# A change to a kernel

A Trainium2 kernel in Tile. Each change is traced through the code before it is run; then its result is given, and at the end why.

## The inputs

The reference program's inputs, by name, type and shape:

~~~text
L0_attn_x: float32 [8, 1024, 256]
L0_attn_mem_W: float32 [256, 256]
L0_attn_mem_b: float32 [256]
L0_attn_P: float32 [10, 256]
L0_attn_Wi: float32 [256, 256]
L0_attn_bi: float32 [256]
L0_attn_Wl1: float32 [256, 256]
L0_attn_bl1: float32 [256]
L0_attn_Wl2: float32 [256, 256]
L0_attn_bl2: float32 [256]
L0_attn_Wo: float32 [256, 256]
L0_attn_bo: float32 [256]
L0_attn_fgate: float32 [1]
L0_attn_lrate: float32 [1]
L0_attn_Wg: float32 [256, 512]
L0_attn_bg: float32 [256]
L0_attn_W1: float32 [1024, 256]
L0_attn_b1: float32 [1024]
L0_attn_W2: float32 [256, 1024]
L0_attn_b2: float32 [256]
L0_attn_g1: float32 [256]
L0_attn_be1: float32 [256]
L0_attn_g2: float32 [256]
L0_attn_be2: float32 [256]
L0_attn_g3: float32 [256]
L0_attn_be3: float32 [256]
L0_ffn_gate_weight: float32 [8, 256]
L0_ffn_ln_gamma: float32 [256]
L0_ffn_ln_beta: float32 [256]
L0_ffn_wi: float32 [8, 256, 1024]
L0_ffn_wo: float32 [8, 1024, 256]
L0_ffn_conf_w1: float32 [128, 256]
L0_ffn_conf_b1: float32 [128]
L0_ffn_conf_w2: float32 [1, 128]
L0_ffn_conf_b2: float32 [1]
L0_ffn_comp_w: float32 [1, 256]
L0_ffn_comp_b: float32 [1]
L1_attn_W_qkv: float32 [768, 256]
L1_attn_W_out: float32 [256, 256]
L1_attn_b_out: float32 [256]
L1_ffn_wg: float32 [256, 8]
L1_ffn_w1: float32 [8, 256, 1024]
L1_ffn_b1: float32 [8, 1024]
L1_ffn_w2: float32 [8, 1024, 256]
L1_ffn_b2: float32 [8, 256]
~~~

## The kernel

This version passes the check below.

~~~python
from contextlib import ExitStack
import concourse.bass as bass
import concourse.tile as tile
from concourse import mybir
from concourse.masks import make_identity
from concourse._compat import with_exitstack
F32 = mybir.dt.float32
I32 = mybir.dt.int32
AF = mybir.ActivationFunctionType
ALU = mybir.AluOpType
AX = mybir.AxisListType
PSUM = bass.MemoryType.PSUM
DRAM = bass.MemoryType.DRAM
B, S, H = 8, 1024, 256
NTOK = B * S
P = 128
NT = NTOK // P
TG = 4
GT = TG * P
NG = NTOK // GT
GB = S // GT
HC = H // P
FF = 1024
FC = FF // P
WIN = 16
HALO = 32
SLOTS = 10
NE = 8
CAP0 = 2 * NTOK // NE // 4
CAP1 = NTOK // NE
EPS = 1e-5
EPS_ATT = 1e-6
EPS_NORM = 1e-12
NEG = -1e30
COLS = {}
_at = 0
for _n, _w in (("bi", HC), ("bl1", HC), ("bl2", HC), ("mem_b", HC), ("bo", HC), ("bg", HC),
               ("g1", HC), ("be1", HC), ("g2", HC), ("be2", HC), ("b1", FC)):
    COLS[_n] = (_at, _w)
    _at += _w
NCOL = _at
ROWS = ("g2", "be2", "b2", "g3", "be3", "gamma", "beta", "b_out")
def _rows(ap):
    return ap.rearrange("(j p) c -> p j c", p=P)
@with_exitstack
def sandwich_kernel(ctx: ExitStack, tc: tile.TileContext, a, out: bass.AP):
    nc = tc.nc
    const = ctx.enter_context(tc.tile_pool(name="const", bufs=1))
    res = ctx.enter_context(tc.tile_pool(name="res", bufs=NG + 2))
    keep = ctx.enter_context(tc.tile_pool(name="keep", bufs=1))
    small = ctx.enter_context(tc.tile_pool(name="small", bufs=4))
    dram = ctx.enter_context(tc.tile_pool(name="dram", bufs=1, space=DRAM))
    x1T_d = dram.tile([NG * P, HC * GT], F32, name="x1T_d")
    tok_d = dram.tile([NTOK, H], F32, name="tok_d")
    eo0_d = dram.tile([NE * CAP0, H], F32, name="eo0_d")
    xt_d = dram.tile([NTOK, H], F32, name="xt_d")
    eo1_d = dram.tile([NE * CAP1, H], F32, name="eo1_d")
    ident = const.tile([P, P], F32, name="ident")
    make_identity(nc, ident)
    ones = const.tile([P, P], F32, name="ones")
    nc.vector.memset(ones, 1.0)
    tri = const.tile([P, P], F32, name="tri")
    nc.gpsimd.affine_select(out=tri, in_=ones, pattern=[[1, P]], compare_op=ALU.is_gt,
                            fill=0.0, base=0, channel_multiplier=-1)
    mhalf = const.tile([P, TG], F32, name="mhalf")
    nc.vector.memset(mhalf, -0.5)
    mask = const.tile([P, HALO + P], F32, name="mask")
    nc.vector.memset(mask, 0.0)
    nc.gpsimd.affine_select(out=mask, in_=mask, pattern=[[1, HALO + P]], compare_op=ALU.is_ge,
                            fill=NEG, base=-(HALO - WIN), channel_multiplier=-1)
    nc.gpsimd.affine_select(out=mask, in_=mask, pattern=[[-1, HALO + P]], compare_op=ALU.is_ge,
                            fill=NEG, base=HALO, channel_multiplier=1)
    cols = const.tile([P, NCOL], F32, name="cols")
    nc.sync.dma_start(cols, a["cols"])
    rows = const.tile([P, len(ROWS), H], F32, name="rows")
    nc.scalar.dma_start(rows.rearrange("p r c -> p (r c)"),
                        a["rows"].rearrange("r c -> (r c)").partition_broadcast(P))
    scal = const.tile([P, 2], F32, name="scal")
    nc.sync.dma_start(scal, a["scal"].partition_broadcast(P))
    def col(name, i):
        at, _ = COLS[name]
        return cols[:, at + i : at + i + 1]
    def row(name):
        return rows[:, ROWS.index(name), :]
    def row4(name):
        return row(name).unsqueeze(1).to_broadcast([P, TG, H])
    bb = const.tile([P, H], F32, name="bb")
    nc.vector.tensor_add(bb, row("be2"), row("b2"))
    nbg = const.tile([P, HC], F32, name="nbg")
    nc.vector.tensor_scalar(nbg, cols[:, COLS["bg"][0] : COLS["bg"][0] + HC], -1.0, None, ALU.mult)
    desc = const.tile([P, NE], F32, name="desc")
    nc.gpsimd.iota(desc, pattern=[[-1, NE]], base=NE, channel_multiplier=0,
                   allow_small_or_imprecise_dtypes=True)
    iota_p = const.tile([P, P], F32, name="iota_p")
    nc.gpsimd.iota(iota_p, pattern=[[1, P]], base=0, channel_multiplier=0,
                   allow_small_or_imprecise_dtypes=True)
    tokid = const.tile([P, NT], F32, name="tokid")
    nc.gpsimd.iota(tokid, pattern=[[P, NT]], base=1, channel_multiplier=1,
                   allow_small_or_imprecise_dtypes=True)
    run = const.tile([P, NE, NT], F32, name="run")
    nc.vector.memset(run, 1.0)
    nc.vector.memset(run[:, :, 0:1], 0.0)
    lg = keep.tile([P, NT, NE], F32, name="lg")
    mr = keep.tile([P, NT, 2], F32, name="mr")
    def rsqrt(dst, src, n):
        nc.gpsimd.tensor_tensor(dst, src, mhalf[:, :n], ALU.pow)
    def ln_stats(views, tag):
        n = len(views)
        st = small.tile([P, n, 6], F32, tag=f"st{n}", name=f"st_{tag}")
        mv = small.tile([P, n, 2], F32, tag=f"mv_{tag}", name=f"mv_{tag}")
        ve = small.tile([P, n], F32, tag=f"ve{n}", name=f"ve_{tag}")
        rs = small.tile([P, n], F32, tag=f"rs_{tag}", name=f"rs_{tag}")
        for i, v in enumerate(views):
            nc.vector.bn_stats(st[:, i, :], v)
            nc.vector.bn_aggr(mv[:, i, :], st[:, i, :])
        nc.vector.tensor_scalar(ve, mv[:, :, 1], EPS, None, ALU.add)
        rsqrt(rs, ve, n)
        return mv, rs
    def ln_apply(dst, src, mv, rs, i):
        nc.vector.tensor_scalar(dst, src, mv[:, i, 0:1], rs[:, i : i + 1], ALU.subtract, ALU.mult)
    def layernorm(dst, src, tag):
        n = dst.shape[1]
        mv, rs = ln_stats([src[:, i, :] for i in range(n)], tag)
        for i in range(n):
            ln_apply(dst[:, i, :], src[:, i, :], mv, rs, i)
        return mv, rs
    def to_features(ps, src, evac, n=TG):
        for c in range(HC):
            t = ps.tile([P, n * P], F32, tag="tp", name="tp")
            for j in range(n):
                nc.tensor.transpose(t[:, j * P : (j + 1) * P], src[:, j, c * P : (c + 1) * P], ident)
            evac(c, t)
    def linear(ps, w, k_in, n_out, evac, n=GT):
        for o in range(n_out):
            t = ps.tile([P, n], F32, tag="mm", name="mm")
            for k, v in enumerate(k_in):
                nc.tensor.matmul(t, w[:, k, o * P : (o + 1) * P], v, start=(k == 0),
                                 stop=(k == len(k_in) - 1))
            evac(o, t)
    def load_w(pool, name, k, eng=None):
        w = pool.tile([P, k, a[name].shape[-1]], F32, name=f"w_{name}")
        (eng or nc.sync).dma_start(w, a[name].rearrange("(k p) o -> p k o", p=P))
        return w
    hddT = {}
    with ExitStack() as ph:
        wp = ph.enter_context(tc.tile_pool(name="w1", bufs=1))
        wi_ = load_w(wp, "WiT", HC, nc.scalar)
        wl1 = load_w(wp, "Wl1T", HC, nc.scalar)
        wl2 = load_w(wp, "Wl2T", HC, nc.scalar)
        wmem = load_w(keep, "memWT", HC, nc.scalar)
        grad = wp.tile([P, HC, H], F32, name="grad")
        efull = [wp.tile([P, 2 * P], F32, name=f"efull{i}") for i in range(4)]
        for e in efull:
            nc.gpsimd.memset(e[:, 0 : P - HALO], 0.0)
        p1 = ph.enter_context(tc.tile_pool(name="p1", bufs=1))
        p2 = ph.enter_context(tc.tile_pool(name="p2", bufs=2))
        p3 = ph.enter_context(tc.tile_pool(name="p3", bufs=3))
        ps2 = ph.enter_context(tc.tile_pool(name="ps2", bufs=2, space=PSUM))
        psm = ph.enter_context(tc.tile_pool(name="psm", bufs=3, space=PSUM))
        psg = ph.enter_context(tc.tile_pool(name="psg", bufs=1, space=PSUM))
        def memory_chain(src, n, hdst):
            N = n * P
            knT = p1.tile([P, HC, N], F32, tag="knT", name="knT")
            to_features(ps2, src, lambda c, t: nc.vector.tensor_copy(knT[:, c, :], t), n)
            kpT = p2.tile([P, HC, N], F32, tag="kpT", name="kpT")
            linear(psm, wi_, [knT[:, k, :] for k in range(HC)], HC,
                   lambda o, t: nc.scalar.activation(kpT[:, o, :], t, AF.Identity, bias=col("bi", o)), N)
            h1T = p1.tile([P, HC, N], F32, tag="h1T", name="h1T")
            linear(psm, wl1, [kpT[:, k, :] for k in range(HC)], HC,
                   lambda o, t: nc.scalar.activation(h1T[:, o, :], t, AF.Silu, bias=col("bl1", o)), N)
            linear(psm, wl2, [h1T[:, k, :] for k in range(HC)], HC,
                   lambda o, t: nc.scalar.activation(hdst[:, o, :], t, AF.Silu, bias=col("bl2", o)), N)
            dT = p1.tile([P, HC, N], F32, tag="dT", name="dT")
            linear(psm, wmem, [hdst[:, k, :] for k in range(HC)], HC,
                   lambda o, t: nc.vector.scalar_tensor_tensor(dT[:, o, :], t, col("mem_b", o), kpT[:, o, :],
                                                               ALU.add, ALU.subtract), N)
            return dT
        def to_tokens(srcT, n, tag):
            dst = p1.tile([P, n, H], F32, tag=tag, name=tag)
            for j0 in range(0, n, 2):
                m = min(2, n - j0)
                t = ps2.tile([P, m, H], F32, tag="tp", name="tp")
                for j in range(m):
                    for c in range(HC):
                        nc.tensor.transpose(t[:, j, c * P : (c + 1) * P],
                                            srcT[:, c, (j0 + j) * P : (j0 + j + 1) * P], ident)
                nc.scalar.copy(dst[:, j0 : j0 + m, :], t)
            return dst
        def accumulate(dtok, htok, n, k, first):
            g = psg.tile([P, HC, H], F32, tag="g", name="g")
            for j in range(HC):
                for i in range(n):
                    nc.tensor.matmul(g[:, j, :], htok[:k, i, j * P : (j + 1) * P], dtok[:k, i, :],
                                     start=(i == 0), stop=(i == n - 1))
            if first:
                nc.vector.tensor_copy(grad, g)
            else:
                nc.vector.tensor_add(grad, grad, g)
        pt = p1.tile([P, 1, H], F32, tag="pt", name="pt")
        nc.gpsimd.memset(pt, 0.0)
        nc.sync.dma_start(pt[:SLOTS, 0, :], a["P"])
        psq = p1.tile([P, H], F32, tag="psq", name="psq")
        pss = small.tile([P, 1], F32, tag="pss", name="pss")
        nc.scalar.activation(psq, pt[:, 0, :], AF.Square, accum_out=pss)
        psc = small.tile([P, 1], F32, tag="psc", name="psc")
        nc.vector.tensor_scalar(psc, pss, EPS_NORM * EPS_NORM, None, ALU.max)
        prn = small.tile([P, 1], F32, tag="prn", name="prn")
        rsqrt(prn, psc, 1)
        pkn = p1.tile([P, 1, H], F32, tag="pkn", name="pkn")
        nc.vector.tensor_scalar(pkn[:, 0, :], pt[:, 0, :], prn, None, ALU.mult)
        hP = p1.tile([P, HC, P], F32, tag="hP", name="hP")
        dP = memory_chain(pkn, 1, hP)
        dPt = to_tokens(dP, 1, "dtok")
        hPt = to_tokens(hP, 1, "htok")
        dPs = p1.tile([P, 1, H], F32, tag="dPs", name="dPs")
        nc.vector.tensor_scalar(dPs, dPt, float(B), None, ALU.mult)
        accumulate(dPs, hPt, 1, SLOTS, True)
        xn_prev = xnT_prev = None
        for g in range(NG):
            start = g % GB == 0
            xg = p2.tile([P, TG, H], F32, tag="xg", name="xg")
            nc.sync.dma_start(xg, _rows(a["x"][g * GT : (g + 1) * GT, :]))
            xn = p3.tile([P, TG, H], F32, tag="xn", name="xn")
            mv, rs = layernorm(xn, xg, "in")
            xnT = p2.tile([P, HC, HALO + GT], F32, tag="xnT", name="xnT")
            to_features(ps2, xn, lambda c, t: nc.scalar.copy(xnT[:, c, HALO:], t))
            if not start:
                nc.gpsimd.tensor_copy(xnT[:, :, :HALO], xnT_prev[:, :, GT:])
            ss = small.tile([P, TG], F32, tag="ss", name="ss")
            nc.vector.scalar_tensor_tensor(ss, mv[:, :, 1], float(H), rs, ALU.mult, ALU.mult)
            nc.vector.tensor_tensor(ss, ss, rs, ALU.mult)
            nc.vector.tensor_scalar(ss, ss, EPS_NORM * EPS_NORM, None, ALU.max)
            rn = small.tile([P, TG], F32, tag="rn", name="rn")
            rsqrt(rn, ss, TG)
            kn = p1.tile([P, TG, H], F32, tag="kn", name="kn")
            for j in range(TG):
                nc.vector.tensor_scalar(kn[:, j, :], xn[:, j, :], rn[:, j : j + 1], None, ALU.mult)
            hd = res.tile([P, HC, GT], F32, tag="res", name=f"hddT{g}")
            hddT[g] = hd
            dT = memory_chain(kn, TG, hd)
            yn = p2.tile([P, TG, H], F32, tag="yn", name="yn")
            for j in range(TG):
                first = start and j == 0
                off = HALO if first else 0
                q = HALO + j * P
                sp = ps2.tile([P, HALO + P], F32, tag="sc", name="sc")
                for c in range(HC):
                    nc.tensor.matmul(sp[:, off:], xnT[:, c, q : q + P],
                                     xnT[:, c, q - HALO + off : q + P], start=(c == 0), stop=(c == HC - 1))
                sm = p2.tile([P, HALO + P], F32, tag="sm", name="sm")
                nc.vector.scalar_tensor_tensor(sm[:, off:], sp[:, off:], float(H) ** -0.5, mask[:, off:],
                                               ALU.mult, ALU.add)
                nmx = small.tile([P, 1], F32, tag="nmx", name="nmx")
                nc.vector.tensor_reduce(nmx, sm[:, off:], AX.X, ALU.max, negate=True)
                ef = efull[(g * TG + j) % 4]
                den = small.tile([P, 1], F32, tag="den", name="den")
                nc.scalar.activation(ef[:, P - HALO + off :], sm[:, off:], AF.Exp, bias=nmx, accum_out=den)
                rd = small.tile([P, 1], F32, tag="rd", name="rd")
                nc.vector.reciprocal(rd, den)
                lo = 1 if first else 0
                te = ps2.tile([P, 2, P], F32, tag="tp", name="te")
                for h in range(lo, 2):
                    nc.tensor.transpose(te[:, h, :], ef[:, h * P : (h + 1) * P], ident)
                eT = p2.tile([P, 2, P], F32, tag="eT", name="eT")
                nc.vector.tensor_copy(eT[:, lo:, :], te[:, lo:, :])
                av = ps2.tile([P, H], F32, tag="sc", name="av")
                nc.tensor.matmul(av, eT[:, 1, :], xn[:, j, :], start=True, stop=first)
                if not first:
                    kprev = xn[:, j - 1, :] if j else xn_prev[:, TG - 1, :]
                    nc.tensor.matmul(av, eT[:, 0, :], kprev, start=False, stop=True)
                nc.vector.scalar_tensor_tensor(yn[:, j, :], av, rd, xn[:, j, :], ALU.mult, ALU.add)
            layernorm(yn, yn, "at")
            x1T = p2.tile([P, HC, GT], F32, tag="x1T", name="x1T")
            to_features(ps2, yn, lambda c, t: nc.vector.tensor_scalar(
                x1T[:, c, :], t, col("g1", c), col("be1", c), ALU.mult, ALU.add))
            nc.sync.dma_start(x1T_d[g * P : (g + 1) * P, :], x1T.rearrange("p c n -> p (c n)"))
            dtok = to_tokens(dT, TG, "dtok")
            htok = to_tokens(hd, TG, "htok")
            accumulate(dtok, htok, TG, P, False)
            xn_prev, xnT_prev = xn, xnT
        sc2 = small.tile([P, 2], F32, tag="sc2", name="sc2")
        nc.vector.tensor_scalar(sc2[:, 0:1], scal[:, 0:1], -1.0, 1.0, ALU.mult, ALU.add)
        nc.vector.tensor_scalar(sc2[:, 1:2], scal[:, 1:2], 2.0 / (B * (S + SLOTS) * H), None, ALU.mult)
        wnew = keep.tile([P, HC, H], F32, name="wnew")
        nc.vector.tensor_scalar(wnew, wmem, sc2[:, 0:1], None, ALU.mult)
        nc.vector.scalar_tensor_tensor(wnew, grad, sc2[:, 1:2], wnew, ALU.mult, ALU.add)
    xr = {}
    with ExitStack() as ph:
        wp = ph.enter_context(tc.tile_pool(name="w2", bufs=1))
        wo_ = load_w(wp, "WoT", HC, nc.scalar)
        wg_ = load_w(wp, "WgT", 2 * HC, nc.scalar)
        w1_ = load_w(wp, "W1T", HC, nc.scalar)
        w2_ = load_w(wp, "W2T", FC, nc.scalar)
        gw = load_w(wp, "gwT", HC, nc.scalar)
        p1 = ph.enter_context(tc.tile_pool(name="q1", bufs=1))
        p2 = ph.enter_context(tc.tile_pool(name="q2", bufs=2))
        pf = ph.enter_context(tc.tile_pool(name="qf", bufs=FC + 4))
        ps2 = ph.enter_context(tc.tile_pool(name="qs2", bufs=2, space=PSUM))
        psm = ph.enter_context(tc.tile_pool(name="qsm", bufs=3, space=PSUM))
        psl = ph.enter_context(tc.tile_pool(name="qsl", bufs=1, space=PSUM))
        for g in range(NG):
            hd = hddT.pop(g)
            xg = p2.tile([P, TG, H], F32, tag="xg", name="xg")
            nc.sync.dma_start(xg, _rows(a["x"][g * GT : (g + 1) * GT, :]))
            x1T = p2.tile([P, HC, GT], F32, tag="x1T", name="x1T")
            nc.sync.dma_start(x1T.rearrange("p c n -> p (c n)"), x1T_d[g * P : (g + 1) * P, :])
            meT = p1.tile([P, HC, GT], F32, tag="meT", name="meT")
            linear(psm, wnew, [hd[:, k, :] for k in range(HC)], HC,
                   lambda o, t: nc.scalar.activation(meT[:, o, :], t, AF.Identity, bias=col("mem_b", o)))
            moT = p2.tile([P, HC, GT], F32, tag="moT", name="moT")
            linear(psm, wo_, [meT[:, k, :] for k in range(HC)], HC,
                   lambda o, t: nc.scalar.activation(moT[:, o, :], t, AF.Identity, bias=col("bo", o)))
            ga = p1.tile([P, HC, GT], F32, tag="ga", name="ga")
            gn = p1.tile([P, HC, GT], F32, tag="gn", name="gn")
            def gates(o, t):
                nc.scalar.activation(ga[:, o, :], t, AF.Sigmoid, bias=col("bg", o))
                nc.scalar.activation(gn[:, o, :], t, AF.Sigmoid, bias=nbg[:, o : o + 1], scale=-1.0)
            linear(psm, wg_, [x1T[:, k, :] for k in range(HC)] + [moT[:, k, :] for k in range(HC)], HC, gates)
            nc.gpsimd.tensor_tensor(gn, gn, moT, ALU.mult)
            nc.vector.scalar_tensor_tensor(ga, ga, 1.0, x1T, ALU.add, ALU.mult)
            nc.gpsimd.tensor_tensor(ga, ga, gn, ALU.add)
            xh = p2.tile([P, TG, H], F32, tag="xh", name="xh")
            tps = []
            for j0 in range(0, TG, 2):
                t = ps2.tile([P, 2, H], F32, tag="tr", name="tr")
                for j in range(2):
                    for c in range(HC):
                        nc.tensor.transpose(t[:, j, c * P : (c + 1) * P],
                                            ga[:, c, (j0 + j) * P : (j0 + j + 1) * P], ident)
                tps += [t[:, 0, :], t[:, 1, :]]
            mv, rs = ln_stats(tps, "x2")
            for j in range(TG):
                ln_apply(xh[:, j, :], tps[j], mv, rs, j)
            x2T = p1.tile([P, HC, GT], F32, tag="x2T", name="x2T")
            to_features(ps2, xh, lambda c, t: nc.scalar.activation(
                x2T[:, c, :], t, AF.Identity, bias=col("be2", c), scale=col("g2", c)))
            nc.gpsimd.tensor_tensor(xh, xh, row4("g2"), ALU.mult)
            nc.gpsimd.tensor_tensor(xh, xh, bb.unsqueeze(1).to_broadcast([P, TG, H]), ALU.add)
            fT = [pf.tile([P, GT], F32, tag="fT", name="fT") for _ in range(FC)]
            linear(psm, w1_, [x2T[:, k, :] for k in range(HC)], FC,
                   lambda o, t: nc.scalar.activation(fT[o], t, AF.Silu, bias=col("b1", o)))
            for j in range(TG):
                t = psm.tile([P, H], F32, tag="mm", name="ff")
                for f in range(FC):
                    nc.tensor.matmul(t, fT[f][:, j * P : (j + 1) * P], w2_[:, f, :], start=(f == 0),
                                     stop=(f == FC - 1))
                nc.vector.tensor_add(xh[:, j, :], xh[:, j, :], t)
            layernorm(xh, xh, "ff")
            nc.vector.tensor_tensor(xh, xh, row4("g3"), ALU.mult)
            nc.vector.tensor_tensor(xh, xh, row4("be3"), ALU.add)
            layernorm(xh, xh, "l0")
            xa = res.tile([P, TG, H], F32, tag="res", name=f"xa{g}")
            xr[g] = xa
            nc.vector.tensor_tensor(xa, xg, xh, ALU.add)
            tk = p2.tile([P, TG, H], F32, tag="tk", name="tk")
            mv, rs = layernorm(tk, xa, "xm")
            nc.gpsimd.tensor_copy(mr[:, g * TG : (g + 1) * TG, 0], mv[:, :, 0])
            nc.gpsimd.tensor_copy(mr[:, g * TG : (g + 1) * TG, 1], rs)
            layernorm(tk, tk, "tk")
            nc.vector.tensor_tensor(tk, tk, row4("gamma"), ALU.mult)
            nc.vector.tensor_tensor(tk, tk, row4("beta"), ALU.add)
            nc.sync.dma_start(_rows(tok_d[g * GT : (g + 1) * GT, :]), tk)
            tkT = p1.tile([P, HC, GT], F32, tag="tkT", name="tkT")
            to_features(ps2, tk, lambda c, t: nc.scalar.copy(tkT[:, c, :], t))
            router(nc, psl, lg, tkT, gw, g)
    didx0 = keep.tile([P, NE * CAP0 // P], I32, name="didx0")
    gidx = keep.tile([P, NT], I32, name="gidx")
    wt = keep.tile([P, NT], F32, name="wt")
    env = (tc, nc, ones, tri, run, desc, iota_p, tokid)
    route(env, lg, CAP0, didx0, gidx, wt)
    experts(tc, nc, ident, tok_d, didx0, CAP0, a["wi"], a["wo"], AF.Gelu, None, None, eo0_d)
    with ExitStack() as ph:
        wp = ph.enter_context(tc.tile_pool(name="w3", bufs=1))
        wqkv = load_w(wp, "WqkvT", HC)
        wout = load_w(wp, "WoutT", HC)
        wg2 = load_w(wp, "wg", HC)
        p1 = ph.enter_context(tc.tile_pool(name="r1", bufs=1))
        p2 = ph.enter_context(tc.tile_pool(name="r2", bufs=2))
        p3 = ph.enter_context(tc.tile_pool(name="r3", bufs=3))
        pk = ph.enter_context(tc.tile_pool(name="rk", bufs=S // P + 4))
        ps2 = ph.enter_context(tc.tile_pool(name="rs2", bufs=2, space=PSUM))
        psm = ph.enter_context(tc.tile_pool(name="rsm", bufs=3, space=PSUM))
        psk = ph.enter_context(tc.tile_pool(name="rsk", bufs=1, space=PSUM))
        for b in range(B):
            xT = []
            kvs = []
            for gg in range(GB):
                g = b * GB + gg
                xa = xr[g]
                eo = p3.tile([P, TG, H], F32, tag="eo", name="eo")
                for j in range(TG):
                    t = g * TG + j
                    gather(nc, eo[:, j, :], eo0_d, gidx[:, t : t + 1])
                xm = p2.tile([P, TG, H], F32, tag="xm", name="xm")
                for j in range(TG):
                    t = g * TG + j
                    nc.vector.tensor_scalar(xm[:, j, :], xa[:, j, :], mr[:, t, 0:1], mr[:, t, 1:2],
                                            ALU.subtract, ALU.mult)
                    nc.vector.scalar_tensor_tensor(xm[:, j, :], eo[:, j, :], wt[:, t : t + 1], xm[:, j, :],
                                                   ALU.mult, ALU.add)
                layernorm(xm, xm, "mo")
                nc.gpsimd.tensor_tensor(xa, xa, xm, ALU.add)
                layernorm(xm, xa, "la")
                xnT = p3.tile([P, HC, GT], F32, tag="xnT", name="xnT")
                to_features(ps2, xm, lambda c, t: nc.scalar.copy(xnT[:, c, :], t))
                xT.append(xnT)
                for j in range(TG):
                    t = psm.tile([P, 2 * H], F32, tag="mm", name="kv")
                    for c in range(HC):
                        nc.tensor.matmul(t, xnT[:, c, j * P : (j + 1) * P], wqkv[:, c, H:], start=(c == 0),
                                         stop=(c == HC - 1))
                    kv = pk.tile([P, 2 * H], F32, tag="kv", name="kv")
                    nc.vector.tensor_scalar(kv[:, :H], t[:, :H], 0.0, EPS_ATT, ALU.max, ALU.add)
                    nc.scalar.copy(kv[:, H:], t[:, H:])
                    kvs.append(kv)
            n = len(kvs)
            pkv = psk.tile([P, HC, H], F32, tag="pkv", name="pkv")
            pks = psk.tile([P, HC], F32, tag="pks", name="pks")
            for c in range(HC):
                for i, kv in enumerate(kvs):
                    nc.tensor.matmul(pkv[:, c, :], kv[:, H + c * P : H + (c + 1) * P], kv[:, :H],
                                     start=(i == 0), stop=(i == n - 1))
            for c in range(HC):
                for i, kv in enumerate(kvs):
                    nc.tensor.matmul(pks[:, c : c + 1], kv[:, c * P : (c + 1) * P], ones[:, 0:1],
                                     start=(i == 0), stop=(i == n - 1))
            vk = p1.tile([P, HC, H], F32, tag="vk", name="vk")
            nc.vector.tensor_copy(vk, pkv)
            mo = p2.tile([P, HC, H + 1], F32, tag="mo", name="mo")
            for d in range(HC):
                t = psm.tile([P, H], F32, tag="mm", name="mo")
                for c in range(HC):
                    nc.tensor.matmul(t, vk[:, c, d * P : (d + 1) * P], wout[:, c, :], start=(c == 0),
                                     stop=(c == HC - 1))
                nc.scalar.copy(mo[:, d, :H], t)
                nc.vector.tensor_copy(mo[:, d, H : H + 1], pks[:, d : d + 1])
            for gg in range(GB):
                g = b * GB + gg
                xa = xr[g]
                qT = p2.tile([P, HC, GT], F32, tag="qT", name="qT")
                linear(psm, wqkv, [xT[gg][:, k, :] for k in range(HC)], HC,
                       lambda o, t: nc.vector.tensor_scalar(qT[:, o, :], t, 0.0, EPS_ATT, ALU.max, ALU.add))
                at = p2.tile([P, TG, H], F32, tag="at", name="at")
                for j in range(TG):
                    t = psm.tile([P, H + 1], F32, tag="mm", name="at")
                    for d in range(HC):
                        nc.tensor.matmul(t, qT[:, d, j * P : (j + 1) * P], mo[:, d, :], start=(d == 0),
                                         stop=(d == HC - 1))
                    z = small.tile([P, 2], F32, tag="z", name="z")
                    nc.vector.tensor_scalar(z[:, 0:1], t[:, H : H + 1], EPS_ATT, None, ALU.add)
                    nc.vector.reciprocal(z[:, 1:2], z[:, 0:1])
                    nc.vector.scalar_tensor_tensor(at[:, j, :], t[:, :H], z[:, 1:2], row("b_out"),
                                                   ALU.mult, ALU.add)
                layernorm(at, at, "ao")
                nc.gpsimd.tensor_tensor(xa, xa, at, ALU.add)
                layernorm(at, xa, "xt")
                nc.sync.dma_start(_rows(xt_d[g * GT : (g + 1) * GT, :]), at)
                xtT = p2.tile([P, HC, GT], F32, tag="xtT", name="xtT")
                to_features(ps2, at, lambda c, t: nc.scalar.copy(xtT[:, c, :], t))
                router(nc, psk, lg, xtT, wg2, g)
    didx1 = keep.tile([P, NE * CAP1 // P], I32, name="didx1")
    route(env, lg, CAP1, didx1, gidx, wt)
    experts(tc, nc, ident, xt_d, didx1, CAP1, a["w1"], a["w2"], AF.Relu, a["eb1"], a["eb2"], eo1_d)
    with ExitStack() as ph:
        p3 = ph.enter_context(tc.tile_pool(name="s3", bufs=3))
        for g in range(NG):
            xa = xr[g]
            eo = p3.tile([P, TG, H], F32, tag="eo", name="eo")
            for j in range(TG):
                t = g * TG + j
                gather(nc, eo[:, j, :], eo1_d, gidx[:, t : t + 1])
                nc.vector.tensor_scalar(eo[:, j, :], eo[:, j, :], wt[:, t : t + 1], None, ALU.mult)
            layernorm(eo, eo, "fo")
            nc.vector.tensor_tensor(eo, xa, eo, ALU.add)
            nc.sync.dma_start(_rows(out[g * GT : (g + 1) * GT, :]), eo)
def gather(nc, dst, src, idx):
    nc.gpsimd.indirect_dma_start(out=dst, out_offset=None, in_=src,
                                 in_offset=bass.IndirectOffsetOnAxis(ap=idx, axis=0),
                                 bounds_check=src.shape[0] - 1, oob_is_err=False)
def router(nc, ps, lg, xT, w, g):
    t = ps.tile([P, TG, NE], F32, tag="lg", name="lgp")
    for j in range(TG):
        for c in range(HC):
            nc.tensor.matmul(t[:, j, :], xT[:, c, j * P : (j + 1) * P], w[:, c, :], start=(c == 0),
                             stop=(c == HC - 1))
    nc.vector.tensor_copy(lg[:, g * TG : (g + 1) * TG, :], t)
def route(env, lg, cap, didx, gidx, wt):
    tc, nc, ones, tri, run, desc, iota_p, tokid = env
    nb = NE * cap // P
    with ExitStack() as ph:
        p1 = ph.enter_context(tc.tile_pool(name="t1", bufs=1))
        p4 = ph.enter_context(tc.tile_pool(name="t4", bufs=4))
        ps = ph.enter_context(tc.tile_pool(name="ts", bufs=1, space=PSUM))
        full = [P, NT, NE]
        def b3(v):
            return v.unsqueeze(2).to_broadcast(full)
        mx = p1.tile([P, NT], F32, name="mx")
        nc.vector.tensor_reduce(mx, lg, AX.X, ALU.max)
        d = p1.tile(full, F32, name="d")
        nc.vector.tensor_tensor(d, lg, b3(mx), ALU.subtract)
        e = p1.tile(full, F32, name="e")
        nc.scalar.activation(e, d, AF.Exp)
        r = p1.tile([P, NT], F32, name="r")
        nc.vector.tensor_reduce(r, e, AX.X, ALU.add)
        nc.vector.reciprocal(r, r)
        oh = p1.tile(full, F32, name="oh")
        nc.vector.scalar_tensor_tensor(oh, d, 0.0, desc.unsqueeze(1).to_broadcast(full), ALU.is_equal, ALU.mult)
        m2 = p1.tile([P, NT], F32, name="m2")
        nc.vector.tensor_reduce(m2, oh, AX.X, ALU.max)
        nc.vector.tensor_tensor(oh, oh, b3(m2), ALU.is_equal)
        ohf = oh.rearrange("p t e -> p (t e)")
        pin = ps.tile(full, F32, name="pin")
        nc.tensor.matmul(pin.rearrange("p t e -> p (t e)"), tri, ohf, start=True, stop=True)
        ptot = ps.tile(full, F32, name="ptot")
        nc.tensor.matmul(ptot.rearrange("p t e -> p (t e)"), ones, ohf, start=True, stop=True)
        tot = p1.tile([P, NE, NT], F32, name="tot")
        nc.vector.tensor_copy(tot, ptot.rearrange("p t e -> p e t"))
        cs = p1.tile([P, NE, NT], F32, name="cs")
        nc.vector.tensor_tensor_scan(cs.rearrange("p e t -> p (e t)"), run.rearrange("p e t -> p (e t)"),
                                     tot.rearrange("p e t -> p (e t)"), 0.0, ALU.mult, ALU.add)
        nc.vector.tensor_tensor(cs, cs, tot, ALU.subtract)
        pos = p1.tile(full, F32, name="pos")
        nc.vector.tensor_tensor(pos, pin, cs.rearrange("p e t -> p t e"), ALU.add)
        nc.vector.tensor_tensor(pos, pos, oh, ALU.mult)
        rank = p1.tile([P, NT], F32, name="rank")
        nc.vector.tensor_reduce(rank, pos, AX.X, ALU.add)
        kp = p1.tile([P, NT], F32, name="kp")
        nc.vector.tensor_scalar(kp, rank, float(cap), None, ALU.is_lt)
        nc.vector.tensor_tensor(wt, r, kp, ALU.mult)
        eb = p1.tile([P, NT], F32, name="eb")
        nc.vector.tensor_scalar(eb, m2, -float(cap), float(NE * cap), ALU.mult, ALU.add)
        sl = p1.tile([P, NT], F32, name="sl")
        nc.vector.scalar_tensor_tensor(sl, rank, float(cap - 1), eb, ALU.min, ALU.add)
        nc.vector.tensor_copy(gidx, sl)
        far = float(1 << 20)
        nc.vector.tensor_scalar(kp, kp, -far, far, ALU.mult, ALU.add)
        nc.vector.tensor_tensor(sl, rank, eb, ALU.add)
        nc.vector.tensor_tensor(sl, sl, kp, ALU.add)
        si = p1.tile([P, NT], I32, name="si")
        nc.vector.tensor_copy(si, sl)
        lo = p1.tile([P, NT], I32, name="lo")
        nc.vector.tensor_scalar(lo, si, P - 1, None, ALU.bitwise_and)
        hi = p1.tile([P, NT], I32, name="hi")
        nc.vector.tensor_scalar(hi, si, 7, None, ALU.arith_shift_right)
        lof = p1.tile([P, NT], F32, name="lof")
        nc.vector.tensor_copy(lof, lo)
        hif = p1.tile([P, NT], F32, name="hif")
        nc.vector.tensor_copy(hif, hi)
        tab = ps.tile([P, nb], F32, name="tab")
        for t in range(NT):
            one = p4.tile([P, P], F32, tag="one", name="one")
            nc.vector.tensor_scalar(one, iota_p, lof[:, t : t + 1], None, ALU.is_equal)
            val = p4.tile([P, nb], F32, tag="val", name="val")
            nc.vector.tensor_scalar(val, iota_p[:, :nb], hif[:, t : t + 1], tokid[:, t : t + 1],
                                    ALU.is_equal, ALU.mult)
            nc.tensor.matmul(tab, one, val, start=(t == 0), stop=(t == NT - 1))
        tf = p1.tile([P, nb], F32, name="tf")
        nc.vector.tensor_scalar(tf, tab, -1.0, 0.0, ALU.add, ALU.max)
        nc.vector.tensor_copy(didx, tf)
def experts(tc, nc, ident, src, didx, cap, w1, w2, act, b1, b2, dst):
    with ExitStack() as ph:
        p2 = ph.enter_context(tc.tile_pool(name="e2", bufs=2))
        pc = ph.enter_context(tc.tile_pool(name="ec", bufs=1))
        p3 = ph.enter_context(tc.tile_pool(name="e3", bufs=3))
        pf = ph.enter_context(tc.tile_pool(name="ef", bufs=FC + 4))
        pst = ph.enter_context(tc.tile_pool(name="est", bufs=2, space=PSUM))
        psh = ph.enter_context(tc.tile_pool(name="esh", bufs=3, space=PSUM))
        pso = ph.enter_context(tc.tile_pool(name="eso", bufs=3, space=PSUM))
        if b1 is not None:
            b1c = pc.tile([P, NE * FC], F32, name="b1c")
            nc.sync.dma_start(b1c, b1)
        for e in range(NE):
            wa = p2.tile([P, HC, FF], F32, tag="wa", name="wa")
            nc.sync.dma_start(wa, w1[e].rearrange("(k p) f -> p k f", p=P))
            wb = p2.tile([P, FC, H], F32, tag="wb", name="wb")
            nc.scalar.dma_start(wb, w2[e].rearrange("(k p) f -> p k f", p=P))
            if b2 is not None:
                b2r = p2.tile([P, H], F32, tag="b2r", name="b2r")
                nc.sync.dma_start(b2r, b2[e].partition_broadcast(P))
            for q in range(cap // GT):
                s0 = e * cap + q * GT
                d = p3.tile([P, TG, H], F32, tag="d", name="d")
                for j in range(TG):
                    i = s0 // P + j
                    gather(nc, d[:, j, :], src, didx[:, i : i + 1])
                dT = p2.tile([P, HC, GT], F32, tag="dT", name="dT")
                for c in range(HC):
                    t = pst.tile([P, GT], F32, tag="tp", name="tp")
                    for j in range(TG):
                        nc.tensor.transpose(t[:, j * P : (j + 1) * P], d[:, j, c * P : (c + 1) * P], ident)
                    nc.vector.tensor_copy(dT[:, c, :], t)
                hT = []
                for f in range(FC):
                    t = psh.tile([P, GT], F32, tag="h", name="h")
                    for c in range(HC):
                        nc.tensor.matmul(t, wa[:, c, f * P : (f + 1) * P], dT[:, c, :], start=(c == 0),
                                         stop=(c == HC - 1))
                    h = pf.tile([P, GT], F32, tag="hT", name="hT")
                    if b1 is None:
                        nc.scalar.activation(h, t, act)
                    else:
                        nc.scalar.activation(h, t, act, bias=b1c[:, e * FC + f : e * FC + f + 1])
                    hT.append(h)
                o = p2.tile([P, TG, H], F32, tag="o", name="o")
                for j in range(TG):
                    t = pso.tile([P, H], F32, tag="o", name="op")
                    for f in range(FC):
                        nc.tensor.matmul(t, hT[f][:, j * P : (j + 1) * P], wb[:, f, :], start=(f == 0),
                                         stop=(f == FC - 1))
                    if b2 is None:
                        nc.vector.tensor_copy(o[:, j, :], t)
                    else:
                        nc.vector.tensor_add(o[:, j, :], t, b2r)
                nc.sync.dma_start(_rows(dst[s0 : s0 + GT, :]), o)
def _layout(i):
    import numpy as np
    def c(x):
        return np.ascontiguousarray(np.asarray(x))
    A = {k[len("L0_attn_"):]: np.asarray(v) for k, v in i.items() if k.startswith("L0_attn_")}
    F = {k[len("L0_ffn_"):]: np.asarray(v) for k, v in i.items() if k.startswith("L0_ffn_")}
    by_partition = [A[n].reshape(-1, P).T for n in COLS]
    by_row = {"g2": A["g2"], "be2": A["be2"], "b2": A["b2"], "g3": A["g3"], "be3": A["be3"],
              "gamma": F["ln_gamma"], "beta": F["ln_beta"], "b_out": np.asarray(i["L1_attn_b_out"])}
    return {
        "x": c(A["x"].reshape(NTOK, H)),
        "P": c(A["P"]),
        "WiT": c(A["Wi"].T), "Wl1T": c(A["Wl1"].T), "Wl2T": c(A["Wl2"].T), "memWT": c(A["mem_W"].T),
        "WoT": c(A["Wo"].T), "WgT": c(A["Wg"].T), "W1T": c(A["W1"].T), "W2T": c(A["W2"].T),
        "cols": c(np.concatenate(by_partition, axis=1)),
        "rows": c(np.stack([by_row[n] for n in ROWS])),
        "scal": c(np.concatenate([A["fgate"], A["lrate"]])),
        "gwT": c(F["gate_weight"].T), "wi": c(F["wi"]), "wo": c(F["wo"]),
        "WqkvT": c(np.asarray(i["L1_attn_W_qkv"]).T), "WoutT": c(np.asarray(i["L1_attn_W_out"]).T),
        "wg": c(i["L1_ffn_wg"]), "w1": c(i["L1_ffn_w1"]), "w2": c(i["L1_ffn_w2"]),
        "eb1": c(np.asarray(i["L1_ffn_b1"]).reshape(NE * FC, P).T), "eb2": c(i["L1_ffn_b2"]),
    }
def kernel(**inputs):
    import concourse.bacc as _bacc
    from concourse.bass_utils import run_bass_kernel_spmd as _run
    nc = _bacc.Bacc("TRN2", target_bir_lowering=False, num_devices=1)
    arrays, args = {}, {}
    for name, v in _layout(inputs).items():
        arrays[f"in_{name}_dram"] = v
        args[name] = nc.dram_tensor(f"in_{name}_dram", v.shape, mybir.dt.from_np(v.dtype), kind="ExternalInput").ap()
    out = nc.dram_tensor("out_0_dram", (NTOK, H), F32, kind="ExternalOutput").ap()
    with tile.TileContext(nc) as tc:
        sandwich_kernel(tc, args, out)
    r = _run(nc, [arrays], core_ids=[0])
    return r.results[0]["out_0_dram"].reshape(B, S, H)
~~~

## The check

Each version is built for the chip and then run in the instruction-level simulator with its race detector on. The run must end, and the outputs must be finite and agree with the reference within bounds. A version can fail by a data race, a semaphore race, a deadlock, NaN or inf, wrong values, a read of memory that it has not written, or a refusal by the build. The simulator fills memory that was never written with NaN and refuses most reads of bytes that still belong to an earlier tile. Tile gives a tile its slot at its first write; tiles of one tag take their slots in the order in which the code first writes them, while other ready work may be reordered; a deadlock over slots is found when the kernel is built.

## Change 1, to the kernel above

~~~diff
--- before.py
+++ after.py
@@ -26,7 +26,7 @@
 HALO = 32
 SLOTS = 10
 NE = 8
-CAP0 = 2 * NTOK // NE // 4
+CAP0 = int(2.0 * (4 * 512) / NE)
 CAP1 = NTOK // NE
 EPS = 1e-5
 EPS_ATT = 1e-6
@@ -160,17 +160,17 @@
         psg = ph.enter_context(tc.tile_pool(name="psg", bufs=1, space=PSUM))
         def memory_chain(src, n, hdst):
             N = n * P
-            knT = p1.tile([P, HC, N], F32, tag="knT", name="knT")
+            knT = p2.tile([P, HC, N], F32, tag="knT", name="knT")
             to_features(ps2, src, lambda c, t: nc.vector.tensor_copy(knT[:, c, :], t), n)
             kpT = p2.tile([P, HC, N], F32, tag="kpT", name="kpT")
             linear(psm, wi_, [knT[:, k, :] for k in range(HC)], HC,
                    lambda o, t: nc.scalar.activation(kpT[:, o, :], t, AF.Identity, bias=col("bi", o)), N)
-            h1T = p1.tile([P, HC, N], F32, tag="h1T", name="h1T")
+            h1T = p2.tile([P, HC, N], F32, tag="h1T", name="h1T")
             linear(psm, wl1, [kpT[:, k, :] for k in range(HC)], HC,
                    lambda o, t: nc.scalar.activation(h1T[:, o, :], t, AF.Silu, bias=col("bl1", o)), N)
             linear(psm, wl2, [h1T[:, k, :] for k in range(HC)], HC,
                    lambda o, t: nc.scalar.activation(hdst[:, o, :], t, AF.Silu, bias=col("bl2", o)), N)
-            dT = p1.tile([P, HC, N], F32, tag="dT", name="dT")
+            dT = p2.tile([P, HC, N], F32, tag="dT", name="dT")
             linear(psm, wmem, [hdst[:, k, :] for k in range(HC)], HC,
                    lambda o, t: nc.vector.scalar_tensor_tensor(dT[:, o, :], t, col("mem_b", o), kpT[:, o, :],
                                                                ALU.add, ALU.subtract), N)
@@ -232,7 +232,7 @@
             nc.vector.tensor_scalar(ss, ss, EPS_NORM * EPS_NORM, None, ALU.max)
             rn = small.tile([P, TG], F32, tag="rn", name="rn")
             rsqrt(rn, ss, TG)
-            kn = p1.tile([P, TG, H], F32, tag="kn", name="kn")
+            kn = p2.tile([P, TG, H], F32, tag="kn", name="kn")
             for j in range(TG):
                 nc.vector.tensor_scalar(kn[:, j, :], xn[:, j, :], rn[:, j : j + 1], None, ALU.mult)
             hd = res.tile([P, HC, GT], F32, tag="res", name=f"hddT{g}")
~~~

### Trace

1. The diff, hunk by hunk.
   - `CAP0` becomes `int(2.0 * (4 * 512) / NE)`. It sizes `eo0_d` and `didx0` and sets the capacity in the first `route` and `experts` calls.
   - In `memory_chain`, `knT`, `h1T` and `dT` move from `p1` (bufs=1) to `p2` (bufs=2).
   - In the group loop, `kn` moves from `p1` to `p2`.
   - No PSUM tag, engine, operand shape or index expression changes.

2. Does `CAP0` change value or type? The old value is 2*8192//8 = 2048, and 2048//4 = 512. The new one is 2.0*2048/8 = 512.0, which `int` makes 512. `eo0_d` keeps 4096 rows, `didx0` keeps 32 columns, and `cap // GT` is still 1. The hunk has no effect.

3. Do the new `p2` tags collide with others there? `p2` held `kpT, xg, xnT, yn, sm, eT, x1T`. The added `knT, h1T, dT, kn` are distinct. The prologue `memory_chain(pkn, 1, hP)` writes [P,2,128] tiles under three of them, and each slot takes the largest shape, [P,2,512].

4. Does rotation expose an old tile? `dT` takes slot 0 in the prologue, slot 1 at g=0 and slot 0 at g=1. At g=1 the prologue's `dP` has been read by `to_tokens(dP, 1, "dtok")`, which precedes the new write in the code. At g=8, and at g=15, the slot's previous owner is two calls back, and its last reader `to_tokens(dT, TG, "dtok")` is in that earlier trip. `kn` is read only by `to_features` in its own trip. Tile orders each reuse after the old tile's accessors, and the second buffer only loosens waiting.

5. Are all bytes written before they are read? Both `c` values of `knT` are written by `knT[:, c, :]`, both `o` values of `h1T` and `dT` by their evacuations, and four `j` values of `kn` by `tensor_scalar`. Each covers its whole tile.

6. Does phase one still fit? A [P,2,512] F32 tile and a [P,4,256] F32 tile are each 4096 bytes per partition. Four tiles gain one buffer each, so growth is 16384 bytes. Sizes below are rounded to 32 bytes.
   - `const`: four 512-byte squares 2048, `mask` 640, `cols` 128, `rows` 8192, `bb` 1024, `tokid` 256, `run` 2048, four tiny tiles 128. Total 14464.
   - `res`: 18 × 4096 = 73728.
   - `keep`: `lg` 2048, `mr` 512, `w_memWT` 2048, `wnew` 2048, `didx0` 128, `gidx` 256, `wt` 256, `didx1` 256. Total 7552.
   - `small`: `st4` 96, twelve `mv_` 384, twelve `rs_` 384, `ve4` 32, ten others 320. That is 1216 × 4 = 4864.
   - `w1`: three weights 6144, `grad` 2048, four `efull` 4096. Total 12288.
   - `p1` now: `pt, psq, pkn, hP, dPs` 5120, `dtok` and `htok` 8192. Total 13312.
   - `p2` now: `kpT, xg, yn, x1T` 16384, `xnT` 4352, `sm` 640, `eT` 1024, plus 16384 moved. That is 38784 × 2 = 77568.
   - `p3`: 3 × 4096 = 12288.

7. The sum is 14464 + 73728 + 7552 + 4864 + 12288 + 13312 + 77568 + 12288 = 216064 bytes. The Trainium skill's SBUF page gives 224 KiB active less 16 KiB of descriptor scratch, about 208 KiB or 212992 bytes. The excess is 3072. Before the change the same sum was 199680, which fits.

8. Could rounding explain the excess? Without it `small` falls to 760 × 4 = 3040 and `const` by 80, giving 214160, still 1168 over. Could late tags be left out? Ten late `mv_`/`rs_` pairs and `z` take 2688 bytes, and `didx0, gidx, wt, didx1` take 896. Leaving those out gives 212480, which would just fit. The outer pools stay open across all phases and share slots by tag, so reserving each whole is the likelier reading, but this leaves some doubt.

9. Do other phases bear on the limit? Phase two sums to 100608 for the outer pools plus 22592 + 20480 + 40960 + 24576 = 209216, below 212992 and unchanged. This agrees with a limit near 208 KiB.

10. Weighing: the constant, tags, rotation and writes all close. The doubled tiles push phase one about 3 KiB past usable SBUF, which would be met during the build, before anything runs. The forecast is a refusal for lack of space, with the remaining doubt in how late tags of outer pools are counted.

Verdict before the run: the build refuses it (chance of passing: 20 in 100).

### Result

The version was refused by the build.

~~~text
ValueError: Not enough space for pool "p3" with 12 kb per partition, max_allocated=0 in MemoryType.SB. There was 8.84375 kb per partition left
  Pool allocated at kernel.py:157
  line 647, in kernel: sandwich_kernel(tc, args, out)
~~~

## Trying a fix

Steps 6 and 7 found this fault. Pool "p3" needs 12 kb and 8.84375 kb remain, so 3.15625 kb, or 3232 bytes, are missing against the 3072 bytes counted there. The four prologue tiles moved onto existing "p2" tags return 4096 bytes, keeping every doubled buffer.

~~~diff
--- before.py
+++ after.py
@@ -197,8 +197,8 @@
             else:
                 nc.vector.tensor_add(grad, grad, g)
-        pt = p1.tile([P, 1, H], F32, tag="pt", name="pt")
+        pt = p2.tile([P, 1, H], F32, tag="xg", name="pt")
         nc.gpsimd.memset(pt, 0.0)
         nc.sync.dma_start(pt[:SLOTS, 0, :], a["P"])
-        psq = p1.tile([P, H], F32, tag="psq", name="psq")
+        psq = p2.tile([P, H], F32, tag="yn", name="psq")
         pss = small.tile([P, 1], F32, tag="pss", name="pss")
         nc.scalar.activation(psq, pt[:, 0, :], AF.Square, accum_out=pss)
@@ -207,7 +207,7 @@
         prn = small.tile([P, 1], F32, tag="prn", name="prn")
         rsqrt(prn, psc, 1)
-        pkn = p1.tile([P, 1, H], F32, tag="pkn", name="pkn")
+        pkn = p2.tile([P, 1, H], F32, tag="kn", name="pkn")
         nc.vector.tensor_scalar(pkn[:, 0, :], pt[:, 0, :], prn, None, ALU.mult)
-        hP = p1.tile([P, HC, P], F32, tag="hP", name="hP")
+        hP = p2.tile([P, HC, P], F32, tag="x1T", name="hP")
         dP = memory_chain(pkn, 1, hP)
         dPt = to_tokens(dP, 1, "dtok")
~~~

Four 1024-byte tags leave `p1`, so 12.84375 kb should remain for the 12 kb of "p3". Each borrowed `p2` slot is 4096 bytes, and its prologue tile has its last use before the loop's tile takes that slot at g=1, so no wait runs in a circle. The remaining risk is a second fault behind the space error; the doubled buffers otherwise change no values. Chance of passing: 92 in 100.

The patched version passed the check.

The pass confirms that the 4096 bytes returned let "p3" fit, with 864 bytes left by the message's count; the patched version was not run on a chip. The patch cures the fault and keeps all four doubled buffers. It gives up the free first slot of four `p2` tags: at g=1 their tiles wait for the prologue tiles. `dPs` could move likewise for 1024 bytes more. The `CAP0` hunk was not tested alone.

## Why change 1 failed

The rule is capacity: the pools open at once must fit together in one partition, each tag taking its largest tile times its bufs, in this kernel the pool's bufs. The Trainium skill's SBUF page gives about 208 KiB usable. That every tag is counted whole, late ones included, and rounded to 32 bytes is likely, not stated by the message. Before the change, single buffers for `knT`, `h1T`, `dT` and `kn` took 16384 bytes less.

On a chip. The build refuses this version, so no program exists and nothing reaches a chip.

The trace in hindsight. Steps 6 and 7 decided it. Step 7's "The excess is 3072" is an estimate that falls short: the message gives 12288 − 9056 = 3232, so 160 bytes of use are outside the count, or the limit is that much lower.

Step 8 leaves open whether small tiles are rounded and late tags counted. At 212992 bytes, an unrounded sum would leave 11120 before `p3`, and one without late tags 12800; the reported 9056 fits neither, and the second would have fitted. Counting everything comes closest, so the doubt leans strongly that way. The patched version's pass agrees with this but cannot tell the counts apart, since 4096 bytes cover the excess under each.

To carry over. When a change adds tiles or buffers to a pool, or enlarges its tiles, add up every tag of every pool open at once, padded and times its bufs, including tags first used in later phases, and compare with about 208 KiB per partition.
